# A change to a kernel

A Trainium2 kernel in Tile for eight cores. Each change is traced through the code before it is run; then its result is given, and at the end why.

## The inputs

From the reference program:

~~~python
kernel_name = 'mk_decoder_postln_d1_seqx_r8_a095b8'
~~~

The reference program's inputs, by name, type and shape, before any split over the cores:

~~~text
x: bfloat16 [4, 512, 128]
ctx_1024: bfloat16 [4, 77, 128]
L0_attn_Wq: bfloat16 [128, 128]
L0_attn_bq: bfloat16 [128]
L0_attn_Wk: bfloat16 [128, 128]
L0_attn_bk: bfloat16 [128]
L0_attn_Wv: bfloat16 [128, 128]
L0_attn_bv: bfloat16 [128]
L0_attn_Wpos: bfloat16 [128, 128]
L0_attn_Wf: bfloat16 [128, 128]
L0_attn_bf: bfloat16 [128]
L0_attn_u: bfloat16 [16, 8]
L0_attn_v: bfloat16 [16, 8]
L0_attn_gamma: bfloat16 [128]
L0_attn_beta: bfloat16 [128]
L0_xattn_wq: bfloat16 [128, 128]
L0_xattn_wk: bfloat16 [128, 128]
L0_xattn_wv: bfloat16 [128, 128]
L0_xattn_wo: bfloat16 [128, 128]
L0_xattn_bo: bfloat16 [128]
L0_ffn_Wg: bfloat16 [128, 8]
L0_ffn_bg: bfloat16 [8]
L0_ffn_W1: bfloat16 [8, 128, 512]
L0_ffn_b1: bfloat16 [8, 512]
L0_ffn_W2: bfloat16 [8, 512, 128]
L0_ffn_b2: bfloat16 [8, 128]
~~~

## The kernel

This version passes the check below.

~~~python
import math
import ml_dtypes
import numpy as np
import concourse.bass as bass
import concourse.tile as tile
from concourse import mybir
BF = mybir.dt.bfloat16
F32 = mybir.dt.float32
U16 = mybir.dt.uint16
ACT = mybir.ActivationFunctionType
ALU = mybir.AluOpType
AX = mybir.AxisListType
NPAIR = 46
NR = 2 * NPAIR
NEG = -30000.0
BATCH = ("core_a", "core_b")
def input_shard_spec():
    return {
        "x": (BATCH, None, None),
        "ctx_1024": (BATCH, None, None),
    }
def _tables():
    k = np.arange(64)
    w = 10000.0 ** (-k / 64)
    t = np.arange(-515, 1030).astype(np.float64)
    nlow = 32
    m = NPAIR - (64 - nlow)
    best = None
    for sc in (0.35, 0.4, 0.45, 0.5, 0.55, 0.6):
        wl = np.pi / 1024 * sc * (np.arange(m) + 0.5)
        ts, tc_ = np.sin(np.outer(t, w[64 - nlow:])), np.cos(np.outer(t, w[64 - nlow:]))
        bs, bc = np.sin(np.outer(t, wl)), np.cos(np.outer(t, wl))
        cs = np.linalg.lstsq(bs, ts, rcond=1e-13)[0]
        cc = np.linalg.lstsq(bc, tc_, rcond=1e-13)[0]
        e = max(abs(bs @ cs - ts).max(), abs(bc @ cc - tc_).max())
        if best is None or e < best[0]:
            best = (e, wl, cs, cc)
    _, wl, cs, cc = best
    wall = np.concatenate([w[: 64 - nlow], wl])
    sinc = np.zeros((NPAIR, 64))
    cosc = np.zeros((NPAIR, 64))
    for i in range(64 - nlow):
        sinc[i, i] = cosc[i, i] = 1
    sinc[64 - nlow:, 64 - nlow:] = cs
    cosc[64 - nlow:, 64 - nlow:] = cc
    e1 = np.zeros((NR, 128))
    e1[:NPAIR, 1::2] = cosc
    e1[NPAIR:, 0::2] = sinc
    e2 = np.zeros((NR, 128))
    e2[:NPAIR, 0::2] = -sinc
    e2[NPAIR:, 1::2] = cosc
    et = np.stack([e1.T, e2.T], 1)
    j = np.arange(512)
    tab = lambda mu: np.concatenate([np.cos(np.outer(wall, mu)), np.sin(np.outer(wall, mu))])
    pe = np.zeros((96, 2, 512))
    pe[:NR, 0] = tab(j + 511)
    pe[:NR, 1] = tab(j - 1)
    for t_ in range(3):
        pe[NR + t_, 1, 128 * (t_ + 1)] = 1
    csn = np.zeros((2, NR, 2, 4, 65))
    gc = np.zeros((2, 4, 2, 4, 64))
    mu = np.zeros((2, 128, 4, 64))
    nd = np.zeros((2, 128, 4, 64))
    vm = np.ones((2, 128, 2))
    for s in range(2):
        for t_ in range(4):
            i = 128 * t_ + 64 * s + np.arange(65)
            csn[s, :, 0, t_] = np.concatenate([np.cos(np.outer(wall, i))] * 2)
            csn[s, :, 1, t_] = np.concatenate([np.sin(np.outer(wall, i))] * 2)
            jj = 128 * t_ + np.arange(128)[:, None]
            ii = i[None, :64]
            mu[s, :, t_] = jj > ii
            nd[s, :, t_] = np.where(jj == ii + 1, NEG, 0.0)
            if s == 1 and t_ < 3:
                gc[s, t_, 1, t_, 63] = NEG
    vm[1, 127, 1] = 0
    return et, pe, csn, gc, mu, nd, vm
def kernel(tc, ins, outs):
    nc = tc.nc
    out = outs[0]
    et, pe, csn, gc, mu, nd, vm = _tables()
    bf = lambda a: np.ascontiguousarray(a).astype(ml_dtypes.bfloat16)
    f4 = lambda a: np.ascontiguousarray(a).astype(np.float32)
    def u16(a):
        a = np.ascontiguousarray(a)
        return a.view(np.uint16).reshape(a.shape[0], -1)
    def pad128(a):
        o = np.zeros((128, a.shape[1]), np.uint16)
        o[: a.shape[0]] = a
        return o
    pr_ = np.arange(128)
    hmn = (pr_[:, None] // 8 == np.arange(16)[None, :]).astype(np.float64)
    hm4n = ((pr_[:, None] % 32) // 8 == np.arange(4)[None, :]).astype(np.float64)
    NB = 10
    rowh = np.minimum(np.arange(NB * 128) // 77, 99).reshape(NB, 128)
    h0 = [min(int(rowh[b].min()), 13) for b in range(NB)]
    vxm = np.zeros((128, NB, 3))
    for b in range(NB):
        for a in range(3):
            vxm[:, b, a] = rowh[b] == h0[b] + a
    def blob(items, name):
        pos, c, parts = {}, 0, []
        for n, arr in items:
            pos[n] = (c, c + arr.shape[-1])
            c += arr.shape[-1]
            parts.append(arr)
        return nc.inline_tensor(np.concatenate(parts, -1), name=name), pos, c
    et = et.reshape(128, -1)
    eth = bf(et)
    etl = bf(et - eth.astype(np.float64))
    c_sa, pos_a, n_a = blob((
        ("eth", u16(eth)),
        ("etl", u16(etl)),
        ("idb", u16(bf(np.eye(128)))),
        ("hm", u16(bf(hmn))),
        ("hm4", u16(bf(hm4n))),
        ("vxm", u16(bf(vxm.reshape(128, -1)))),
        ("hmf", u16(f4(hmn))),
        ("hg", u16(f4(pr_[:, None] // 32 == np.arange(4)[None, :]))),
        ("l1", u16(f4(np.stack([pr_ != 127, pr_ == 127], 1)))),
    ), "c_sa")
    c_sb = nc.inline_tensor(f4(np.eye(128)), name="c_sb")
    st2 = lambda fn: np.stack([fn(0), fn(1)])
    c_dy, pos_d, n_d = blob((
        ("cst", st2(lambda s: pad128(u16(f4(csn[s].reshape(NR, -1)))))),
        ("mu", st2(lambda s: mu[s].reshape(128, 256).astype(np.uint16))),
        ("nd", st2(lambda s: u16(bf(nd[s].reshape(128, 256))))),
        ("vm", st2(lambda s: u16(f4(vm[s])))),
    ), "c_dy")
    c_pe = nc.inline_tensor(bf(pe), name="c_pe")
    gq = np.zeros((2, 128 - NR, 16, 512))
    gq[:, 0:4] = gc.reshape(2, 4, 1, 512)
    c_gc = nc.inline_tensor(bf(gq), name="c_gc")
    pid = nc.partition_id()
    par = pid % 2
    SC = 1.0 / math.sqrt(128.0)
    SC2 = 8.0 ** -0.5
    E = mybir.EngineType
    with (
        tc.sbuf_pool(name="sb", bufs=1) as sb,
        tc.sbuf_pool(name="wk", bufs=3) as wk,
        tc.psum_pool(name="ps", bufs=1) as ps,
        tc.manual_schedule(engines={E.PE, E.DVE, E.Activation, E.Pool}),
    ):
        arm = [""]
        def T(shape, dt=BF, name=None):
            return sb.tile(shape, dt, name=arm[0] + name)
        cnt = [0]
        def PB(bank, shape, dt=F32, name="pb"):
            cnt[0] += 1
            return ps.tile(shape, dt, name=f"{name}_{cnt[0]}", offset=2048 * bank)
        W = {}
        def load_w(key, eng=None):
            t = T([128, 128], name="w_" + key)
            (eng or nc.sync).dma_start(out=t[:], in_=ins[key][:, :])
            W[key] = t
        x_sb = T([128, 4, 128], name="x_sb")
        nc.sync.dma_start(out=x_sb[:], in_=ins["x"][0].rearrange("(j p) f -> p j f", p=128))
        sta = T([128, n_a], U16, name="sta")
        nc.sync.dma_start(out=sta[:], in_=c_sa[:, :])
        load_w("L0_attn_Wpos")
        vec = T([128, 8], name="vec")
        col = lambda i, ap: nc.sync.dma_start(out=vec[:, i:i + 1], in_=ap)
        col(0, ins["L0_attn_gamma"][:, None])
        col(1, ins["L0_attn_beta"][:, None])
        load_w("L0_attn_Wk")
        load_w("L0_attn_Wq")
        col(3, ins["L0_attn_bk"][:, None])
        col(2, ins["L0_attn_bq"][:, None])
        load_w("L0_attn_Wv")
        ctx = T([77, 128], name="ctx")
        nc.sync.dma_start(out=ctx[:], in_=ins["ctx_1024"][0])
        load_w("L0_xattn_wk")
        load_w("L0_xattn_wv")
        load_w("L0_xattn_wo")
        load_w("L0_xattn_wq")
        bvc = T([128, 1], name="bvc")
        nc.sync.dma_start(out=bvc[:], in_=ins["L0_attn_bv"][:, None])
        load_w("L0_attn_Wf")
        bfb = T([128, 128], name="bfb")
        nc.sync.dma_start(out=bfb[:], in_=ins["L0_attn_bf"][None, :].to_broadcast([128, 128]))
        idft = T([128, 128], F32, name="idft")
        idf = idft[:]
        dy = T([128, n_d], U16, name="dy")
        nc.gpsimd.dma_start(out=dy[:], in_=c_dy[bass.ds(par, 1)].rearrange("o p c -> p (o c)"))
        nc.gpsimd.dma_start(out=vec[:, 5:6], in_=ins["L0_attn_v"].rearrange("h d -> (h d)")[:, None])
        nc.gpsimd.dma_start(out=vec[:, 4:5], in_=ins["L0_attn_u"].rearrange("h d -> (h d)")[:, None])
        kt = T([128, 2, 4, 512], name="kt")
        nc.gpsimd.dma_start(out=kt[0:96, :, 0], in_=c_pe[:, :, :])
        V = T([128, 4, 16, 9], name="V")
        nc.gpsimd.memset(V[:, :, :, 8:9], 1.0)
        kz = T([128, 1280], name="kz")
        nc.gpsimd.memset(kz[:, 1232:1280], 0.0)
        cr = T([128, 1280], name="cr")
        nc.gpsimd.memset(cr[:, 1232:1280], 0.0)
        G = T([128, 16, 2, 256], name="G")
        nc.gpsimd.dma_start(out=G[NR:128].rearrange("r h k c -> r h (k c)"), in_=c_gc[bass.ds(par, 1)].rearrange("o r h c -> (o r) h c"))
        sl = lambda n, p=128: sta[0:p, pos_a[n][0]:pos_a[n][1]]
        idb = sl("idb").bitcast(BF)
        hm = sl("hm").bitcast(BF)
        hm4 = sl("hm4").bitcast(BF)
        vxm_t = sl("vxm").bitcast(BF).rearrange("p (b a) -> p b a", a=3)
        hmf = sl("hmf").bitcast(F32)
        hg = sl("hg").bitcast(F32)
        l1 = sl("l1").bitcast(F32)
        eth, etl = sl("eth").bitcast(BF), sl("etl").bitcast(BF)
        dl = lambda n, p=128: dy[0:p, pos_d[n][0]:pos_d[n][1]]
        cst = dl("cst", NR).bitcast(F32).rearrange("p (k t c) -> p k t c", k=2, t=4)
        mut = dl("mu")
        ndt = dl("nd").bitcast(BF)
        vmt = dl("vm").bitcast(F32)
        nc.scalar.preload_act_table_set("natural_log_exp_and_others")
        eps = T([128, 1], F32, name="eps")
        nc.vector.memset(eps[:], 1e-5)
        xnT = T([128, 640], name="xnT")
        nc.vector.memset(xnT[:, 512:640], 0.0)
        def ln_rs(mv, rs):
            nc.scalar.activation(rs, mv, ACT.Ln, bias=eps[:], scale=1.0)
            nc.scalar.activation(rs, rs, ACT.Exp, scale=-0.5)
        s6 = T([128, 4, 6], F32, name="ln0_st")
        mv = T([128, 4, 2], F32, name="ln0_mv")
        rs = T([128, 4], F32, name="ln0_rs")
        for j in range(4):
            nc.vector.bn_stats(s6[:, j], x_sb[:, j])
        for j in range(4):
            nc.vector.bn_aggr(mv[:, j], s6[:, j])
        ln_rs(mv[:, :, 1], rs[:])
        vecf = T([128, 8], F32, name="vecf")
        nc.vector.tensor_copy(vecf[:, 0:2], vec[:, 0:2])
        gam, bet, bq, bk, uu, vv = (vecf[:, i:i + 1] for i in range(6))
        xh = T([128, 4, 128], name="xh")
        for j in range(4):
            nc.vector.tensor_scalar(xh[:, j], x_sb[:, j], mv[:, j, 0:1], rs[:, j:j + 1], op0=ALU.subtract, op1=ALU.mult)
        def warm(n, bank=7, cols=512):
            pw = PB(bank, [128, 512], name="pw")
            for _ in range(n):
                nc.tensor.matmul(pw[:, 0:cols], lhsT=idb, rhs=sta[:, 0:cols].bitcast(BF), start=True, stop=True)
        pp = PB(6, [128, 2 * NR], name="pp")
        nc.tensor.matmul(pp[:], lhsT=W["L0_attn_Wpos"][:], rhs=eth, start=True, stop=False)
        nc.tensor.matmul(pp[:], lhsT=W["L0_attn_Wpos"][:], rhs=etl, start=False, stop=True)
        p1 = T([128, 2 * NR], name="p1")
        nc.scalar.copy(p1[:], pp[:])
        pz = [T([128, 2, NR], name=f"pz{h}") for h in range(16)]
        def make_pz(h, eng):
            o = pz[h][:].rearrange("p k r -> p (k r)")
            if eng is nc.scalar:
                nc.scalar.activation(o, p1[:], ACT.Copy, scale=hmf[:, h:h + 1])
            else:
                eng.tensor_scalar(o, p1[:], hmf[:, h:h + 1], None, op0=ALU.mult)
        warm(3)
        pxt = PB(0, [128, 512], BF, name="pxt")
        for j in range(4):
            nc.tensor.transpose(pxt[:, 128 * j:128 * (j + 1)], xh[:, j], idb)
        warm(2)
        for h in (0, 1, 2, 3, 8, 9):
            make_pz(h, nc.scalar)
        nc.vector.tensor_scalar(xnT[:, 0:512], pxt[:], gam, bet, op0=ALU.mult, op1=ALU.add)
        xow = T([128, 4, 66], name="xow")
        off = par * 64
        nc.vector.tensor_copy(xow[:, :, 0:64], xnT[:, bass.ds(off, 512)].rearrange("p (t c) -> p t c", t=4)[:, :, 0:64])
        nc.vector.tensor_copy(xow[:, :, 64:66], xnT[:, bass.ds(off + 64, 512)].rearrange("p (t c) -> p t c", t=4)[:, :, 0:2])
        nc.vector.tensor_copy(vecf[:, 2:4], vec[:, 2:4])
        nc.vector.tensor_copy(vecf[:, 4:6], vec[:, 4:6])
        bqq = T([128, 2], F32, name="bqq")
        nc.vector.tensor_tensor(bqq[:], vecf[:, 4:6], bq.to_broadcast([128, 2]), op=ALU.add)
        pk = PB(2, [128, 512], name="pk")
        nc.tensor.matmul(pk[:], lhsT=W["L0_attn_Wk"][:], rhs=xnT[:, 0:512], start=True, stop=True)
        pq = PB(1, [128, 4, 66], name="pq")
        nc.tensor.matmul(pq[:], lhsT=W["L0_attn_Wq"][:], rhs=xow[:], start=True, stop=True)
        warm(1)
        kT = T([128, 512], name="kT")
        nc.scalar.activation(kT[:], pk[:], ACT.Identity, bias=bk)
        qv = T([128, 4, 66], name="qv")
        nc.vector.tensor_scalar(qv[:], pq[:], bqq[:, 1:2], None, op0=ALU.add)
        qu = T([128, 256], name="qu")
        nc.scalar.activation(qu[:].rearrange("p (t c) -> p t c", t=4), pq[:, :, 0:64], ACT.Identity, bias=bqq[:, 0:1])
        for i in range(2):
            nc.vector.tensor_copy(kt[96:128, i, 0], kT[0:32])
        nc.scalar.activation(G[96:128, 1], qu[0:32, None].to_broadcast([32, 2, 256]), ACT.Copy, scale=hmf[0:32, 1:2])
        for h in (4, 5, 6, 7):
            make_pz(h, nc.gpsimd)
        xo = T([128, 256], name="xo")
        xv = ins["x"][0].rearrange("(t s r i) f -> s t r (i f)", t=4, s=2, i=2)
        nc.gpsimd.dma_start(out=xo[:], in_=xv[bass.ds(par, 1)].rearrange("o t r e -> (o t) r e"))
        for g in range(4):
            if g:
                nc.sync.dma_start(out=kt[0:96, :, g], in_=c_pe[:, :, :])
                nc.sync.dma_start(out=kt[96:128, :, g], in_=kT[32 * g:32 * g + 32][:, None].to_broadcast([32, 2, 512]))
            for h in range(max(2, 4 * g), 4 * g + 4):
                a = 96 + 8 * (h % 4)
                nc.sync.dma_start(out=G[a:a + 8, h], in_=qu[8 * h:8 * h + 8][:, None].to_broadcast([8, 2, 256]))
            if g == 0:
                nc.sync.dma_start(out=idft[:], in_=c_sb[:, :])
        bob = T([128, 128], name="bob")
        nc.sync.dma_start(out=bob[:], in_=ins["L0_xattn_bo"][None, :].to_broadcast([128, 128]))
        wg = T([128, 8], name="wg")
        nc.sync.dma_start(out=wg[:], in_=ins["L0_ffn_Wg"][:, :])
        bgb = T([128, 8], name="bgb")
        nc.sync.dma_start(out=bgb[:], in_=ins["L0_ffn_bg"][None, :].to_broadcast([128, 8]))
        b2 = T([8, 128], name="b2")
        nc.sync.dma_start(out=b2[:], in_=ins["L0_ffn_b2"][:, :])
        w1 = T([128, 8, 512], name="w1")
        w2 = T([128, 8, 4, 128], name="w2")
        for e in range(0, 8, 4):
            nc.sync.dma_start(out=w1[:, e:e + 4], in_=ins["L0_ffn_W1"][e:e + 4].rearrange("e f h -> f e h"))
            nc.sync.dma_start(out=w2[:, e:e + 4], in_=ins["L0_ffn_W2"][e:e + 4].rearrange("e (c p) f -> p e c f", p=128))
        w1l = T([128, 8, 512], name="w1l")
        for e in range(0, 8, 4):
            nc.sync.dma_start(out=w1l[:, e:e + 4].rearrange("p e h -> p (e h)"), in_=ins["L0_ffn_W1"][e:e + 4, 127].rearrange("(o e) h -> o e h", o=1).to_broadcast([128, 4, 512]))
        S = {}
        def extra_mask():
            qx = T([128, 16, 4], name="qx")
            S["qx"] = qx
            nc.vector.tensor_mul(qx[:], qv[:, None, :, 64].to_broadcast([128, 16, 4]), hm[:, :, None].to_broadcast([128, 16, 4]))
        def extra_mm():
            px = PB(5, [NR, 2, 16, 4], name="px")
            S["px"] = px
            for k_ in range(2):
                nc.tensor.matmul(px[:, k_], lhsT=p1[:, NR * k_:NR * (k_ + 1)], rhs=S["qx"][:].rearrange("p h t -> p (h t)"), start=True, stop=True)
        tts = {}
        def stage_g(h, bank=6):
            pg = PB(bank, [NR, 2, 4, 64], name="pg")
            for k_ in range(2):
                nc.tensor.matmul(pg[:, k_], lhsT=pz[h][:, k_], rhs=qv[:, :, 0:64], start=True, stop=True)
            tt = wk.tile([NR, 2, 4, 64], BF, name="tt")
            nc.vector.tensor_mul(tt[:], pg[:], cst[:, :, :, 0:64])
            gu = G[0:NR, h, 1].rearrange("p (t c) -> p t c", t=4)
            nc.gpsimd.tensor_add(gu[:, :, 0:63], tt[:, 0, :, 1:64], tt[:, 1, :, 1:64])
            tts[h] = tt
        def stage_gl(h):
            tt = tts.pop(h)
            gl = G[0:NR, h, 0].rearrange("p (t c) -> p t c", t=4)
            nc.vector.tensor_add(gl, tt[:, 0], tt[:, 1])
        Ps = {}
        def scores(h):
            g = h // 4
            pS = PB(2 * (h % 2), [128, 4, 256], name="pS")
            pU = PB(4, [128, 256], name="pU")
            gl, gu = G[:, h, 0], G[:, h, 1]
            lk = lambda J: kt[:, 0, g, 128 * J:128 * (J + 1)]
            uk = lambda J: kt[:, 1, g, 128 * J:128 * (J + 1)]
            for J in range(4):
                nc.tensor.matmul(pS[:, J, 64 * J:256], lhsT=lk(J), rhs=gl[:, 64 * J:256], start=True, stop=True)
            for J in range(4):
                nc.tensor.matmul(pU[:, 64 * J:64 * J + 64], lhsT=uk(J), rhs=gu[:, 64 * J:64 * J + 64], start=(J == 0), stop=False, skip_group_check=True)
                if J:
                    nc.tensor.matmul(pS[:, J, 0:64 * J], lhsT=uk(J), rhs=gu[:, 0:64 * J], start=True, stop=True)
            nc.tensor.matmul(pU[:], lhsT=idb, rhs=ndt, start=False, stop=True, skip_group_check=True)
            f = pS[:].rearrange("p j i -> p (j i)")
            dmix = bass.AP(f.tensor, f.offset, [f.ap[0], [320, 4], [1, 64]])
            nc.vector.copy_predicated(dmix, mut.rearrange("p (t c) -> p t c", t=4), pU[:].rearrange("p (t c) -> p t c", t=4))
            return pS
        def stage_e(h, pS):
            P = wk.tile([128, 4, 128, 2], BF, name="P", bufs=4)
            nc.scalar.activation(P[:].rearrange("p j n i -> p j (n i)"), pS[:], ACT.Exp, scale=SC)
            Ps[h] = P
        def stage_pv(pO, h, P, tiles=(0, 1)):
            for i in tiles:
                for J in range(4):
                    nc.tensor.matmul(pO[:, i, h], lhsT=P[:, J, :, i], rhs=V[:, J, h], start=(h == 0 and i == 0 and J == 0), stop=False, skip_group_check=True)
        def zero_diag_scores():
            pks = PB(5, [128, 4, 66], name="pks")
            nc.tensor.matmul(pks[:], lhsT=W["L0_attn_Wk"][:], rhs=xow[:], start=True, stop=True)
            zp = T([128, 256], name="zp")
            S["zp"] = zp
            nc.vector.scalar_tensor_tensor(zp[:].rearrange("p (t c) -> p t c", t=4), pks[:, :, 1:65], bk, qu[:].rearrange("p (t c) -> p t c", t=4), op0=ALU.add, op1=ALU.mult)
        def zero_diag_mm():
            pz0 = PB(5, [128, 2, 16], name="pz0")
            zpv = S["zp"][:].rearrange("p (n i) -> p i n", i=2)
            for i in range(2):
                nc.tensor.matmul(pz0[:, i], lhsT=zpv[:, i], rhs=hm, start=True, stop=True)
            return pz0
        def zero_diag_w():
            pz0 = zero_diag_mm()
            w0 = T([128, 2, 16], F32, name="w0")
            S["w0"] = w0
            nc.scalar.activation(w0[:], pz0[:], ACT.Exp, scale=SC)
        def zero_diag_mask():
            w0 = S["w0"]
            nc.gpsimd.tensor_mul(w0[:], w0[:], vmt[:, :, None].to_broadcast([128, 2, 16]))
        def zero_diag_v():
            xsh = T([128, 2, 128], name="xsh")
            for i in range(2):
                nc.gpsimd.tensor_copy(xsh[:, i].rearrange("p (t r) -> p t r", t=4), xow[:, :, 1:65].rearrange("p t (r i) -> p i t r", i=2)[:, i])
            S["xsh"] = xsh
        def zero_diag_wv():
            pvs = PB(5, [128, 2, 128], name="pvs")
            for i in range(2):
                nc.tensor.matmul(pvs[:, i], lhsT=S["xsh"][:, i], rhs=W["L0_attn_Wv"][:], start=True, stop=True)
            vs = T([128, 2, 16, 9], F32, name="vs")
            S["vs"] = vs
            nc.scalar.copy(vs[:, :, :, 0:8], pvs[:].rearrange("p i (h d) -> p i h d", d=8))
        def zero_diag_mul():
            vs = S["vs"]
            wv = T([128, 2, 16, 9], name="wv")
            S["wv"] = wv
            nc.gpsimd.memset(vs[:, :, :, 8:9], 1.0)
            nc.gpsimd.tensor_mul(wv[:], vs[:], S["w0"][:, :, :, None].to_broadcast([128, 2, 16, 9]))
        def zero_diag_acc(pO, wv):
            for i in range(2):
                nc.tensor.matmul(pO[:, i].rearrange("p h d -> p (h d)"), lhsT=idb, rhs=wv[:, i].rearrange("p h d -> p (h d)"), start=False, stop=False, skip_group_check=True)
        xw = T([128, 4, 128], name="xw")
        def xa_w1():
            ptr = PB(5, [128, 2, 128], BF, name="ptr")
            nc.tensor.transpose(ptr[:, 0], W["L0_xattn_wk"][:], idb)
            nc.tensor.transpose(ptr[:, 1, 0:77], ctx[:], idb[0:77, 0:77])
            nc.scalar.copy(xw[:, 0], ptr[:, 0])
            nc.scalar.copy(xw[:, 3, 0:77], ptr[:, 1, 0:77])
        def xa_w2():
            ptr = PB(5, [128, 2, 128], BF, name="ptr")
            nc.tensor.transpose(ptr[:, 0], W["L0_xattn_wv"][:], idb)
            nc.tensor.transpose(ptr[:, 1], W["L0_xattn_wo"][:], idb)
            nc.scalar.copy(xw[:, 1:3], ptr[:, 0:2])
        def xa_rep():
            nc.gpsimd.tensor_copy(cr[:, 0:1232].rearrange("p (h j) -> p h j", j=77), xw[:, 3, None, 0:77].to_broadcast([128, 16, 77]))
        def xa_k():
            pk2 = PB(5, [128, 77], name="pk2")
            nc.tensor.matmul(pk2[:], lhsT=xw[:, 0], rhs=xw[:, 3, 0:77], start=True, stop=True)
            kp = T([128, 4, 77], name="kp")
            S["kp"] = kp
            nc.vector.tensor_mul(kp[:], pk2[:, None].to_broadcast([128, 4, 77]), hm4[:, :, None].to_broadcast([128, 4, 77]))
        wqm = T([128, 4, 128], name="wqm")
        def mask_wq(g):
            nc.gpsimd.tensor_scalar(wqm[:, g], W["L0_xattn_wq"][:], hg[:, g:g + 1], None, op0=ALU.mult)
        def xa_kz(g):
            pkz = PB(5, [128, 308], name="pkz")
            nc.tensor.matmul(pkz[:], lhsT=wqm[:, g], rhs=S["kp"][:].rearrange("p a j -> p (a j)"), start=True, stop=True)
            nc.scalar.copy(kz[:, 308 * g:308 * (g + 1)], pkz[:])
        VX = T([128, NB, 3, 9], name="VX")
        def xa_v():
            pvx = PB(5, [128, NB, 24], name="pvx")
            for b in range(NB):
                nc.tensor.matmul(pvx[:, b], lhsT=cr[:, 128 * b:128 * (b + 1)], rhs=xw[:, 1, 8 * h0[b]:8 * h0[b] + 24], start=True, stop=True)
            nc.vector.tensor_mul(VX[:, :, :, 0:8], pvx[:].rearrange("p b (a d) -> p b a d", d=8), vxm_t[:, :, :, None].to_broadcast([128, NB, 3, 8]))
        xr = T([128, 2, 128], F32, name="xr")
        def bias_rows():
            pbv = PB(5, [128, 128], name="pbv")
            nc.tensor.matmul(pbv[:], lhsT=bvc[:].to_broadcast([128, 128]), rhs=W["L0_attn_Wf"][:], start=True, stop=True)
            bfv = T([128, 128], F32, name="bfv")
            nc.vector.tensor_add(bfv[:], pbv[:], bfb[:])
            nc.gpsimd.tensor_add(xr[:], xo[:].rearrange("p (i f) -> p i f", i=2), bfv[:, None].to_broadcast([128, 2, 128]))
        def w1_rows(e):
            nc.gpsimd.tensor_sub(w1[:, e], w1[:, e], w1l[:, e])
            if e % 4 == 3:
                nc.sync.dma_start(out=w1[127:128, e - 3:e + 1], in_=ins["L0_ffn_b1"][e - 3:e + 1].rearrange("(o e) h -> o e h", o=1))
        wgf = T([128, 8], F32, name="wgf")
        def ffn_prep():
            nc.gpsimd.tensor_copy(VX[:, :, :, 8:9], vxm_t[:, :, :, None])
            nc.gpsimd.tensor_copy(wgf[:], wg[:])
        extra_mask()
        nc.vector.tensor_scalar(G[96:128, 0], qu[0:32, None].to_broadcast([32, 2, 256]), hmf[0:32, 0:1], None, op0=ALU.mult)
        stage_g(0)
        extra_mm()
        tx = T([NR, 2, 16, 4], name="tx")
        nc.vector.tensor_mul(tx[:], S["px"][:], cst[:, :, None, :, 64].to_broadcast([NR, 2, 16, 4]))
        stage_gl(0)
        nc.gpsimd.tensor_add(G[0:NR, :, 1].rearrange("p h (t c) -> p h t c", t=4)[:, :, :, 63], tx[:, 0], tx[:, 1])
        stage_g(1, 7)
        stage_gl(1)
        stage_g(2)
        pO = PB(7, [128, 2, 16, 9], name="pO")
        def values():
            pvv = PB(5, [128, 4, 128], name="pvv")
            for j in range(4):
                nc.tensor.matmul(pvv[:, j], lhsT=xnT[:, 128 * j:128 * (j + 1)], rhs=W["L0_attn_Wv"][:], start=True, stop=True)
            nc.scalar.copy(V[:, :, :, 0:8], pvv[:].rearrange("p j (h d) -> p j h d", d=8))
        act_pz = {0: 10, 1: 11, 2: 12, 3: 13, 7: 14, 8: 15}
        pre = {
            0: [values],
            2: [zero_diag_scores],
            3: [zero_diag_w],
            4: [zero_diag_wv],
            5: [xa_w1],
            6: [xa_w2],
            7: [xa_k, lambda: zero_diag_acc(pO, S["wv"])],
            8: [bias_rows],
            9: [lambda: xa_kz(0)],
            10: [lambda: xa_kz(1)],
            11: [lambda: xa_kz(2)],
            12: [lambda: xa_kz(3)],
            13: [xa_v],
        }
        post = {
            1: [zero_diag_v],
            3: [zero_diag_mask],
            2: [lambda: mask_wq(0)],
            4: [zero_diag_mul],
            5: [lambda: mask_wq(1)],
            6: [xa_rep],
            7: [lambda: mask_wq(2)],
            8: [lambda: mask_wq(3)],
            9: [ffn_prep],
            12: [lambda: w1_rows(0)],
            13: [lambda: w1_rows(1)],
            14: [lambda: w1_rows(2)],
        }
        for h in range(15):
            pS = scores(h)
            if h + 2 < 16:
                stage_gl(h + 2)
            if h + 3 < 16:
                stage_g(h + 3)
            for fn in pre.get(h, ()):
                fn()
            stage_e(h, pS)
            if h in act_pz:
                make_pz(act_pz[h], nc.scalar)
            if h >= 2:
                stage_pv(pO, h - 2, Ps.pop(h - 2))
            for fn in post.get(h, ()):
                fn()
        pS15 = scores(15)
        stage_pv(pO, 13, Ps.pop(13))
        P15 = wk.tile([128, 4, 128, 2], BF, name="P", bufs=4)
        nc.scalar.activation(P15[:].rearrange("p j n i -> p j (n i)"), pS15[:], ACT.Exp, scale=SC)
        for e in range(3, 8):
            w1_rows(e)
        fin = T([128, 2, 128], name="fin")
        recs = T([128, 4, 16], F32, name="recs")
        flag = T([1, 1], mybir.dt.int32, name="flag")
        ones = T([128, 1], name="ones")
        nc.gpsimd.memset(ones[:], 1.0)
        def divide(o, name, r):
            rec = recs[:, r, :, None]
            on = T([128, 16, 8], name=name + "_on")
            nc.vector.reciprocal(rec, o[:, :, 8:9])
            nc.vector.tensor_mul(on[:], o[:, :, 0:8], rec.to_broadcast([128, 16, 8]))
            return on
        def turn(on, name, bank):
            oT = T([128, 128], name=name + "_oT")
            pot = PB(bank, [128, 128], BF, name=name + "_pot")
            nc.tensor.transpose(pot[:], on[:].rearrange("p h d -> p (h d)"), idb)
            nc.scalar.copy(oT[:], pot[:])
            return oT
        def project(oT, Wo, py):
            nc.tensor.matmul(py[:], lhsT=oT[:], rhs=Wo, start=False, stop=True, skip_group_check=True)
        class LN:
            def __init__(self, name, dt=F32, x=None):
                self.x = x if x is not None else T([128, 2, 128], dt, name=name + "_x")
                self.s6 = T([128, 2, 6], F32, name=name + "_st")
                self.mv = T([128, 2, 2], F32, name=name + "_mv")
                self.rs = T([128, 2], F32, name=name + "_rs")
            def stats(self, r, i):
                nc.vector.bn_stats(self.s6[:, i], r)
                nc.vector.bn_aggr(self.mv[:, i], self.s6[:, i])
                ln_rs(self.mv[:, i, 1:2], self.rs[:, i:i + 1])
            def norm(self, r, i):
                nc.vector.tensor_scalar(self.x[:, i], r, self.mv[:, i, 0:1], self.rs[:, i:i + 1], op0=ALU.subtract, op1=ALU.mult)
        def attention_safe():
            vneg = T([128, 2], F32, name="vneg")
            nc.vector.tensor_scalar(vneg[:], vmt, -1.0, 1.0e30, op0=ALU.add, op1=ALU.mult)
            pz0 = zero_diag_mm()
            z0 = T([128, 2, 16], F32, name="z0")
            nc.vector.tensor_mul(z0[:], pz0[:], vmt[:, :, None].to_broadcast([128, 2, 16]))
            nc.vector.tensor_add(z0[:], z0[:], vneg[:, :, None].to_broadcast([128, 2, 16]))
            w0 = T([128, 2, 16], F32, name="w0")
            pO = PB(7, [128, 2, 16, 9], name="pO")
            for h in range(16):
                pS = scores(h)
                raw = wk.tile([128, 4, 128, 2], F32, name="raw", bufs=1)
                nc.vector.tensor_copy(raw[:].rearrange("p j n i -> p j (n i)"), pS[:])
                P = wk.tile([128, 4, 128, 2], BF, name="P", bufs=4)
                for i in range(2):
                    pT = PB(6, [128, 4, 128], name="pT")
                    for J in range(4):
                        nc.tensor.transpose(pT[:, J], raw[:, J, :, i], idf)
                    m = wk.tile([128, 2], F32, name="m", bufs=2)
                    nc.vector.tensor_reduce(m[:, 0:1], pT[:].rearrange("p j k -> p (j k)"), axis=AX.X, op=ALU.max)
                    nc.vector.tensor_max(m[:, 0:1], m[:, 0:1], z0[:, i, h:h + 1])
                    nc.vector.tensor_scalar(m[:, 1:2], m[:, 0:1], -SC, None, op0=ALU.mult)
                    Pq = wk.tile([128, 4, 128], BF, name="Pq", bufs=2)
                    nc.scalar.activation(Pq[:], pT[:], ACT.Exp, bias=m[:, 1:2], scale=SC)
                    nc.scalar.activation(w0[:, i, h:h + 1], z0[:, i, h:h + 1], ACT.Exp, bias=m[:, 1:2], scale=SC)
                    pP = PB(5, [128, 4, 128], BF, name="pP")
                    for J in range(4):
                        nc.tensor.transpose(pP[:, J], Pq[:, J], idb)
                    nc.vector.tensor_copy(P[:, :, :, i], pP[:])
                stage_pv(pO, h, P)
            nc.vector.tensor_mul(w0[:], w0[:], vmt[:, :, None].to_broadcast([128, 2, 16]))
            wv = T([128, 2, 16, 9], name="wv")
            nc.vector.tensor_mul(wv[:], S["vs"][:], w0[:, :, :, None].to_broadcast([128, 2, 16, 9]))
            zero_diag_acc(pO, wv)
            return pO
        def cross_safe(p2, P2, i):
            raw = wk.tile([128, NB, 128], F32, name="raw2", bufs=1)
            nc.vector.tensor_copy(raw[:], p2[:])
            sq = wk.tile([128, NB * 128], F32, name="sq", bufs=1)
            for b in range(NB):
                pT = PB(7 if i == 0 else 0, [128, 128], name="pT")
                nc.tensor.transpose(pT[:], raw[:, b], idf)
                nc.vector.tensor_copy(sq[:, 128 * b:128 * (b + 1)], pT[:])
            sv = sq[:, 0:1232].rearrange("p (h j) -> p h j", j=77)
            m = wk.tile([128, 16], F32, name="m2", bufs=2)
            nc.vector.tensor_reduce(m[:], sv, axis=AX.X, op=ALU.max)
            nc.vector.tensor_sub(sv, sv, m[:, :, None].to_broadcast([128, 16, 77]))
            Pq = wk.tile([128, NB * 128], BF, name="Pq2", bufs=2)
            nc.vector.memset(Pq[:, 1232:1280], 0.0)
            nc.scalar.activation(Pq[:, 0:1232], sq[:, 0:1232], ACT.Exp, scale=SC2)
            for b in range(NB):
                pP = PB(7 if i == 0 else 0, [128, 128], BF, name="pP")
                nc.tensor.transpose(pP[:], Pq[:, 128 * b:128 * (b + 1)], idb)
                nc.vector.tensor_copy(P2[:, i, b], pP[:])
        def rest(pO, last, safe):
            py1 = [PB(b, [128, 128], name="py1") for b in (6, 5)]
            for i in range(2):
                nc.tensor.matmul(py1[i][:], lhsT=idf, rhs=xr[:, i], start=True, stop=False, skip_group_check=True)
            last()
            warm(1, 1)
            on = [divide(pO[:, i], f"a1{i}", i) for i in range(2)]
            oT = [turn(on[i], f"a1{i}", (4, 0)[i]) for i in range(2)]
            ln1 = LN("ln1")
            for i in range(2):
                project(oT[i], W["L0_attn_Wf"][:], py1[i])
                ln1.stats(py1[i][:], i)
            warm(2, 1)
            x1T = T([128, 256], name="x1T")
            x1b = T([128, 2, 128], F32, name="x1b")
            px1 = [PB(b, [128, 128], name="px1") for b in (4, 7)]
            for i in range(2):
                ln1.norm(py1[i][:], i)
                nc.tensor.transpose(px1[i][:], ln1.x[:, i], idf)
                nc.scalar.copy(x1T[:, 128 * i:128 * (i + 1)], px1[i][:])
            for i in range(2):
                nc.vector.tensor_add(x1b[:, i], ln1.x[:, i], bob[:])
            P2 = T([128, 2, NB, 128], name="P2")
            p2 = [PB(0, [128, NB, 128], name="p2"), PB(3, [128, NB, 128], name="p2")]
            pO2 = [PB(6, [128, 16, 9], name="pO2"), PB(7, [128, 16, 9], name="pO2")]
            for i in range(2):
                for b in range(NB):
                    nc.tensor.matmul(p2[i][:, b], lhsT=kz[:, 128 * b:128 * (b + 1)], rhs=x1T[:, 128 * i:128 * (i + 1)], start=True, stop=True)
                if safe:
                    cross_safe(p2[i], P2, i)
                else:
                    nc.scalar.activation(P2[:, i], p2[i][:], ACT.Exp, scale=SC2)
            py2 = []
            on2 = []
            oT2 = []
            for i in range(2):
                for b in range(NB):
                    nc.tensor.matmul(pO2[i][:, h0[b]:h0[b] + 3].rearrange("p a d -> p (a d)"), lhsT=P2[:, i, b], rhs=VX[:, b].rearrange("p a d -> p (a d)"), start=(b == 0), stop=(b == NB - 1), skip_group_check=True)
                py2.append(PB((0, 3)[i], [128, 128], name="py2"))
                nc.tensor.matmul(py2[i][:], lhsT=idf, rhs=x1b[:, i], start=True, stop=False, skip_group_check=True)
                on2.append(divide(pO2[i], f"a2{i}", 2 + i))
                if i == 0:
                    oT2.append(turn(on2[0], "a20", 1))
            ln2 = LN("ln2")
            project(oT2[0], xw[:, 2], py2[0])
            oT2.append(turn(on2[1], "a21", 4))
            ln2.stats(py2[0][:], 0)
            if not safe:
                okm = T([128, 64], F32, name="okm")
                okb = T([128, 64], name="okb")
                rf = recs[:].rearrange("p r h -> p (r h)")
                nc.vector.tensor_scalar(okm[:], rf, 1e30, None, op0=ALU.is_le)
                nc.vector.scalar_tensor_tensor(okb[:], rf, 1e-30, okm[:], op0=ALU.is_ge, op1=ALU.mult)
            project(oT2[1], xw[:, 2], py2[1])
            ln2.stats(py2[1][:], 1)
            warm(3, 2)
            x2T = T([128, 256], name="x2T")
            x2Tf = T([128, 256], F32, name="x2Tf")
            px2 = [PB(b, [128, 128], name="px2") for b in (6, 7)]
            nc.scalar.preload_act_table_set("gelu_apprx_tanh_and_others")
            for i in range(2):
                ln2.norm(py2[i][:], i)
                nc.tensor.transpose(px2[i][:], ln2.x[:, i], idf)
            warm(2, 2, 256)
            for i in range(2):
                nc.vector.tensor_scalar(x2T[:, 128 * i:128 * (i + 1)], px2[i][:], l1[:, 0:1], l1[:, 1:2], op0=ALU.mult, op1=ALU.add)
            for i in range(2):
                nc.vector.tensor_copy(x2Tf[:, 128 * i:128 * (i + 1)], px2[i][:])
            x2 = ln2.x
            acc = T([128, 2, 128], F32, name="acc")
            phs = {}
            hts = {}
            def ffn_up(k):
                e, c2 = k // 2, k % 2
                ph = PB(k % 4, [128, 2, 256], name="ph")
                phs[k] = ph
                for a in range(2):
                    c = 2 * c2 + a
                    nc.tensor.matmul(ph[:, a], lhsT=w1[:, e, 128 * c:128 * (c + 1)], rhs=x2T[:], start=True, stop=True)
            def ffn_act(k):
                ph = phs.pop(k)
                hT = wk.tile([128, 2, 256], BF, name="hT", bufs=6)
                hts[k] = hT
                for t in ((0, 1) if k == 15 else (slice(None),)):
                    v = slice(None) if k < 15 else slice(128 * t, 128 * t + 128)
                    nc.scalar.activation(hT[:, :, v], ph[:, :, v], ACT.Gelu_apprx_tanh)
            pye = {}
            def ffn_down(k, tiles=(0, 1)):
                e, c2 = k // 2, k % 2
                hT = hts[k]
                if c2 == 0:
                    t = PB((6, 7, 4, 5)[e % 4], [128, 2, 128], name="pye") if e < 7 else None
                    pye[e] = [PB(b, [128, 128], name="pye") for b in (7, 0)] if e == 7 else [t[:, i] for i in range(2)]
                py = pye[e]
                for i in tiles:
                    for a in range(2):
                        nc.tensor.matmul(py[i][:] if e == 7 else py[i], lhsT=hT[:, a, 128 * i:128 * (i + 1)], rhs=w2[:, e, 2 * c2 + a], start=(c2 == 0 and a == 0 and (i == 0 or e == 7)), stop=(c2 == 1 and a == 1), skip_group_check=True)
            sel = T([128, 2, 8], F32, name="sel")
            def ffn_acc(e, tiles=(0, 1)):
                py = pye[e]
                for i in tiles:
                    nc.vector.scalar_tensor_tensor(acc[:, i], py[i][:] if e == 7 else py[i], sel[:, i, e:e + 1], (x2 if e == 0 else acc)[:, i], op0=ALU.mult, op1=ALU.add)
            for k in range(2):
                ffn_up(k)
                ffn_act(k)
            pr5 = PB(5, [128, 80], name="plg")
            plg = pr5[:, 0:16].rearrange("p (i e) -> p i e", i=2)
            for i in range(2):
                nc.tensor.matmul(plg[:, i], lhsT=x2Tf[:, 128 * i:128 * (i + 1)], rhs=wgf[:], start=True, stop=True)
            if not safe:
                pok = pr5[0:1, 16:80]
                nc.tensor.matmul(pok, lhsT=ones[:], rhs=okb[:], start=True, stop=True)
            lg = T([128, 2, 8], F32, name="lg")
            nc.vector.tensor_add(lg[:], plg, bgb[:, None].to_broadcast([128, 2, 8]))
            mx = T([128, 2, 8], F32, name="mx")
            for i in range(2):
                nc.vector.max(mx[:, i], lg[:, i])
            ld = T([128, 2, 8], F32, name="ld")
            nc.vector.tensor_sub(ld[:], lg[:], mx[:, :, 0:1].to_broadcast([128, 2, 8]))
            for k in range(2, 4):
                ffn_up(k)
                ffn_act(k)
                if k == 2:
                    th = T([128, 2, 8], F32, name="th")
                    nc.scalar.activation(th[:], ld[:], ACT.Tanh, scale=0.5)
            nc.vector.memset(mx[:, :, 2:8], -3.0e38)
            rp = T([128, 2, 8], F32, name="rp")
            for i in range(2):
                nc.vector.match_replace(rp[:, i], mx[:, i], lg[:, i], 3.0e38)
            msk = T([128, 2, 8], F32, name="msk")
            nc.vector.tensor_scalar(msk[:], rp[:], 2.9e38, None, op0=ALU.is_ge)
            if not safe:
                nok = T([1, 1], F32, name="nok")
                nc.vector.tensor_reduce(nok[:], pok, axis=AX.X, op=ALU.add)
                nc.vector.tensor_scalar(flag[:], nok[:], 8191.5, None, op0=ALU.is_lt)
            pr = T([128, 2, 8], F32, name="pr")
            om = T([128, 2, 8], F32, name="om")
            nc.vector.tensor_scalar(om[:], th[:], -1.0, 1.0, op0=ALU.mult, op1=ALU.add)
            nc.vector.reciprocal(om[:], om[:])
            nc.vector.scalar_tensor_tensor(pr[:], th[:], 1.0, om[:], op0=ALU.add, op1=ALU.mult)
            nc.vector.tensor_mul(sel[:], pr[:], msk[:])
            zz = T([128, 2], F32, name="zz")
            nc.vector.tensor_reduce(zz[:], pr[:], axis=AX.X, op=ALU.add)
            ssum = T([128, 2], F32, name="ssum")
            nc.vector.tensor_reduce(ssum[:], sel[:], axis=AX.X, op=ALU.add)
            den = T([128, 2], F32, name="den")
            nc.vector.scalar_tensor_tensor(den[:], zz[:], 1e-8, ssum[:], op0=ALU.mult, op1=ALU.add)
            rden = T([128, 2], F32, name="rden")
            nc.vector.reciprocal(rden[:], den[:])
            nc.vector.tensor_mul(sel[:], sel[:], rden[:, :, None].to_broadcast([128, 2, 8]))
            ln3 = LN("ln3", BF, fin)
            for k in range(16):
                if k == 15:
                    break
                ffn_down(k)
                if k + 4 < 16:
                    ffn_up(k + 4)
                    ffn_act(k + 4)
                if k % 2:
                    ffn_acc(k // 2)
                if k == 8:
                    selb = T([128, 2, 8], name="selb")
                    nc.vector.tensor_copy(selb[:], sel[:])
                if k == 9:
                    pst = PB(5, [8, 2, 128], BF, name="pst")
                    for i in range(2):
                        nc.tensor.transpose(pst[:, i], selb[:, i], idb)
                    selT = T([8, 2, 128], name="selT")
                    nc.vector.tensor_copy(selT[:], pst[:])
                if k == 11:
                    pb2 = PB(5, [128, 2, 128], name="pb2")
                    for i in range(2):
                        nc.tensor.matmul(pb2[:, i], lhsT=selT[:, i], rhs=b2[:], start=True, stop=True)
                    nc.vector.tensor_add(acc[:], pb2[:], acc[:])
            nc.scalar.preload_act_table_set("natural_log_exp_and_others")
            for i in range(2):
                ffn_down(15, (i,))
                ffn_acc(7, (i,))
                ln3.stats(acc[:, i], i)
            for i in range(2):
                ln3.norm(acc[:, i], i)
        def last_pv():
            stage_pv(pO, 14, Ps.pop(14))
            stage_pv(pO, 15, P15)
        rest(pO, last_pv, False)
        need = nc.values_load(flag[:], min_val=0, max_val=1)
        with tc.If(need > 0, preferred_fallthrough_block=False):
            arm[0] = "safe_"
            rest(attention_safe(), lambda: None, True)
        every = T([128, 8, 256], name="every")
        finf = fin[:].rearrange("p i f -> p (i f)")
        with tc.collective(replica_groups=[list(range(8))], shared_outs=[every[:]], sems=1) as cc:
            (recv,) = cc.sems
            cc.remote_dma_broadcast_einops(every[:], finf, remote_sem=recv, repeat="R p f -> S p R f")
            cc.wait_inc(recv, 16, acquire=[every[:]])
        ov = out.rearrange("b (t s r i) f -> b s t r (i f)", t=4, s=2, i=2)
        for c in range(8):
            eng = nc.gpsimd if c % 2 else nc.sync
            eng.dma_start(out=ov[c // 2, c % 2], in_=every[:, c])
~~~

## The check

Each version is built for the chip and then run in the instruction-level simulator with its race detector on. The run must end, and the outputs must be finite and agree with the reference within bounds. A version can fail by a data race, a semaphore race, a deadlock, NaN or inf, wrong values, a read of memory that it has not written, or a refusal by the build. The simulator fills memory that was never written with NaN and refuses most reads of bytes that still belong to an earlier tile. Tile gives a tile its slot at its first write; tiles of one tag take their slots in the order in which the code first writes them, while other ready work may be reordered; a deadlock over slots is found when the kernel is built.

## Change 1, to the kernel above

~~~diff
--- before.py
+++ after.py
@@ -581,12 +581,13 @@
             nc.vector.tensor_mul(wv[:], S["vs"][:], w0[:, :, :, None].to_broadcast([128, 2, 16, 9]))
             zero_diag_acc(pO, wv)
             return pO
-        def cross_safe(p2, P2, i):
+        def cross_safe(p2s, P2, i):
             raw = wk.tile([128, NB, 128], F32, name="raw2", bufs=1)
-            nc.vector.tensor_copy(raw[:], p2[:])
+            for lo, hi in ((0, 2), (2, 6), (6, NB)):
+                nc.vector.tensor_copy(raw[:, lo:hi], p2s(i, lo, hi))
             sq = wk.tile([128, NB * 128], F32, name="sq", bufs=1)
             for b in range(NB):
-                pT = PB(7 if i == 0 else 0, [128, 128], name="pT")
+                pT = PB(7 if i == 0 else 1, [128, 128], name="pT")
                 nc.tensor.transpose(pT[:], raw[:, b], idf)
                 nc.vector.tensor_copy(sq[:, 128 * b:128 * (b + 1)], pT[:])
             sv = sq[:, 0:1232].rearrange("p (h j) -> p h j", j=77)
@@ -597,7 +598,7 @@
             nc.vector.memset(Pq[:, 1232:1280], 0.0)
             nc.scalar.activation(Pq[:, 0:1232], sq[:, 0:1232], ACT.Exp, scale=SC2)
             for b in range(NB):
-                pP = PB(7 if i == 0 else 0, [128, 128], BF, name="pP")
+                pP = PB(7 if i == 0 else 1, [128, 128], BF, name="pP")
                 nc.tensor.transpose(pP[:], Pq[:, 128 * b:128 * (b + 1)], idb)
                 nc.vector.tensor_copy(P2[:, i, b], pP[:])
         def rest(pO, last, safe):
@@ -623,29 +624,32 @@
             for i in range(2):
                 nc.vector.tensor_add(x1b[:, i], ln1.x[:, i], bob[:])
             P2 = T([128, 2, NB, 128], name="P2")
-            p2 = [PB(0, [128, NB, 128], name="p2"), PB(3, [128, NB, 128], name="p2")]
-            pO2 = [PB(6, [128, 16, 9], name="pO2"), PB(7, [128, 16, 9], name="pO2")]
-            for i in range(2):
-                for b in range(NB):
-                    nc.tensor.matmul(p2[i][:, b], lhsT=kz[:, 128 * b:128 * (b + 1)], rhs=x1T[:, 128 * i:128 * (i + 1)], start=True, stop=True)
+            runs = ((0, 2), (2, 6), (6, NB))
+            p2t = [{lo: PB(3 * i + (2, 0, 1)[n], [128, 4, 128], name="p2") for n, (lo, hi) in enumerate(runs)} for i in range(2)]
+            p2s = lambda i, lo, hi: p2t[i][lo][:, 0:hi - lo]
+            pO2 = [p2t[i][0][:].rearrange("p b n -> p (b n)")[:, 256:400].rearrange("p (h d) -> p h d", d=9) for i in range(2)]
+            py2 = [PB(b, [128, 128], name="py2") for b in (6, 7)]
+            for i in range(2):
+                for lo, hi in runs:
+                    for b in range(lo, hi):
+                        nc.tensor.matmul(p2t[i][lo][:, b - lo], lhsT=kz[:, 128 * b:128 * (b + 1)], rhs=x1T[:, 128 * i:128 * (i + 1)], start=True, stop=True)
+                    if not safe:
+                        nc.scalar.activation(P2[:, i, lo:hi], p2s(i, lo, hi), ACT.Exp, scale=SC2)
                 if safe:
-                    cross_safe(p2[i], P2, i)
-                else:
-                    nc.scalar.activation(P2[:, i], p2[i][:], ACT.Exp, scale=SC2)
-            py2 = []
+                    cross_safe(p2s, P2, i)
+            for i in range(2):
+                nc.tensor.matmul(py2[i][:], lhsT=idf, rhs=x1b[:, i], start=True, stop=False, skip_group_check=True)
             on2 = []
             oT2 = []
             for i in range(2):
                 for b in range(NB):
                     nc.tensor.matmul(pO2[i][:, h0[b]:h0[b] + 3].rearrange("p a d -> p (a d)"), lhsT=P2[:, i, b], rhs=VX[:, b].rearrange("p a d -> p (a d)"), start=(b == 0), stop=(b == NB - 1), skip_group_check=True)
-                py2.append(PB((0, 3)[i], [128, 128], name="py2"))
-                nc.tensor.matmul(py2[i][:], lhsT=idf, rhs=x1b[:, i], start=True, stop=False, skip_group_check=True)
                 on2.append(divide(pO2[i], f"a2{i}", 2 + i))
                 if i == 0:
-                    oT2.append(turn(on2[0], "a20", 1))
+                    oT2.append(turn(on2[0], "a20", 0))
             ln2 = LN("ln2")
             project(oT2[0], xw[:, 2], py2[0])
-            oT2.append(turn(on2[1], "a21", 4))
+            oT2.append(turn(on2[1], "a21", 3))
             ln2.stats(py2[0][:], 0)
             if not safe:
                 okm = T([128, 64], F32, name="okm")
@@ -658,7 +662,7 @@
             warm(3, 2)
             x2T = T([128, 256], name="x2T")
             x2Tf = T([128, 256], F32, name="x2Tf")
-            px2 = [PB(b, [128, 128], name="px2") for b in (6, 7)]
+            px2 = [PB(b, [128, 128], name="px2") for b in (4, 5)]
             nc.scalar.preload_act_table_set("gelu_apprx_tanh_and_others")
             for i in range(2):
                 ln2.norm(py2[i][:], i)
~~~

### Trace

1. Hunks in order.
- `cross_safe` takes a function `p2s` instead of one tile. It fills `raw` by three copies over blocks 0:2, 2:6 and 6:10.
- Its `pT` and its `pP` for i = 1 move from bank 0 to bank 1.
- In `rest`, the two ten-block `p2` tiles become six one-bank tiles `p2t[i][lo]`. `pO2[i]` becomes a view in the (0,2) tile. `py2` is made early in banks 6 and 7. Exp runs once per run, and the `py2` identity matmuls move ahead of the `pO2` loop.
- `turn` for "a20" and "a21" moves to banks 0 and 3.
- `px2` moves from banks 6, 7 to banks 4, 5.

2. Bank arithmetic. `PB(3 * i + (2, 0, 1)[n], [128, 4, 128], ...)` gives, for i = 0, lo 0 in bank 2, lo 2 in bank 0, lo 6 in bank 1. For i = 1 it gives banks 5, 3, 4. Each tile is 4·128·4 = 2048 bytes, exactly one bank. Banks 6 and 7 remain for `py2`, so the eight tiles are disjoint.

3. Run indices. First trip: lo 0, hi 2 writes blocks 0 and 1 as `[:, 0]`, `[:, 1]`. Middle: lo 2, hi 6 writes `[:, 0]` to `[:, 3]`. Last: lo 6, hi 10 writes `[:, 0]` to `[:, 3]`. `p2s` reads `[:, 0:hi - lo]`, that is 2, 4 and 4 blocks, all written. The outputs `P2[:, i, lo:hi]` and `raw[:, lo:hi]` have the same shape and together cover all ten blocks. No unwritten PSUM column is read here.

4. The `pO2` view. The (0,2) tile flattens to 512 columns; 256:400 is 144 = 16·9 columns, viewed as `(h d)` with d = 9. The score blocks 0 and 1 use columns 0:256, so there is no byte overlap. The slice `h0[b]:h0[b] + 3` ends at most at 13 + 3 = 16, and flattening `a d` stays contiguous: 27 columns. `divide` takes `o[:, :, 8:9]`, which an access pattern allows as well as a tile; `divide(pO[:, i], ...)` already passes one.

5. Does the clear made by `start=(b == 0)` spoil anything in bank 2? The Trainium skill's PSUM page says such a matmul clears the written bits of the whole bank in the quadrants it touches, and leaves the data. The score groups in columns 0:256 each opened and closed with `start=True, stop=True`, and none adds afterwards. After the clear, columns 256:400 have clear bits: a block's first write to a column overwrites and later ones add. Only b = 0 has the flag, so partial sums of heads shared by neighbouring blocks survive. Heads 0 to 15 are all reached: rows 0 to 1231 run through heads 0 to 15, and the last view starts at 13. The sums are right.

6. Can that clear or write collide with Exp still reading bank 2? The first `pO2` matmul has `lhsT=P2[:, i, b]` with b = 0, which the activation over lo 0, hi 2 produced. That one activation does all reads of columns 0:256, so the read is over before the matmul can start. In the safe branch the chain is `raw` copy, transpose, `sq`, Exp, transpose, `P2`, longer still. The data dependence closes it, besides Tile's same-bank ordering inside a tile.

7. Predecessors of the six tiles, with per-engine program order under `manual_schedule`. Bank 2 and 3: `pS15`, last read by the `P15` Exp, traced before `rest`. Bank 0: the "a11" `pot`, copied by `turn`. Bank 1: the warm tile. Bank 5: `py1[1]`, last read by `ln1.norm` for i = 1. Bank 4: `px1[0]`, copied into `x1T`. Every last access is traced before the new first write, so Tile's release wait points backwards and no cycle arises.

8. `py2` is made before `cross_safe` writes `pT` in bank 7; is that an ownership error? `py2[1]` is first written by `matmul(py2[i][:], lhsT=idf, ...)`, after both trips of the loop. A tile takes its slot at its first write, so bank 7 goes `px1[1]`, then each `pT` and `pP` of i = 0, then `py2[1]`. Each of those temporaries is copied out by its `tensor_copy` before then. Bank 6 goes `py1[0]` to `py2[0]`; `ln1.norm` for i = 0 came earlier.

9. Safe branch, i = 1, bank 1. `p2t[0][6]` was read only by `raw[:, 6:10]` in the i = 0 call, before i = 1's `pT`. The scores of i = 1 sit in banks 5, 3, 4, and `pO2[0]` in bank 2 has not begun. Bank 1 is free. `raw` and `sq` have one buffer; their second use waits for i = 0's transposes and reads, all earlier in the code.

10. Does `py2`'s open group survive until `project`? It starts in bank 6 and bank 7 with `stop=False`. Until `project(oT2[i], ...)` the TensorE writes go to `pO2` (2, 5), `pot` (0, 3) and `warm(3, 2)` (2). None touches 6 or 7, so the bits stay set and `start=False` adds onto the `x1b` seed. `x1b` is complete, since its two additions precede.

11. `turn` banks. "a20" writes bank 0, last read by Exp of run 2:6 for i = 0 (or the `raw` copy). The transpose follows `divide(pO2[0])`, which follows all ten `pO2` matmuls, including blocks 2 to 5. "a21" in bank 3 likewise follows the i = 1 blocks. Each is one 256-byte-wide bf16 output in its own tile, legal for a transpose.

12. `warm(3, 2)` overwrites bank 2, which holds `pO2[0]`. Its only readers are the reciprocal and multiply in `divide`, both traced earlier, and the release covers the whole `p2t[0][0]` tile. No later line reads `pO2[0]`; `okm` reads `recs` in SBUF.

13. `px2` in banks 4, 5. Bank 4 held `p2t[1][6]`, read by Exp; bank 5 held `pO2[1]`, read by `divide`, before. `x2T` and `x2Tf` then read `px2`. Next owners: `pr5` in bank 5 is first written by a matmul that needs `x2Tf`, after the copy; `pye` e = 2 takes bank 4 much later. `pye` e = 0 and 1 take banks 6, 7, whose `py2` readers were `ln2.stats` and `ln2.norm`, traced earlier. `ph` banks 0 to 3 follow `pot`, the warm tiles and `p2t[0][6]`, all read or finished by then.

14. Engines and names. Exp reads PSUM on ScalarE and writes bf16 SBUF; the vector copies read one PSUM input. `runs`, `p2t` and `p2s` are bound before use, and `cross_safe` gets `p2s` as an argument with `i`, `lo`, `hi` in the right order. Exp of one run may overlap TensorE on the next run, but in another bank, which the PSUM page permits.

15. Forecast: no fault was found. The riskiest access is `pO2` sharing a bank with the scores of blocks 0 and 1; `lhsT=P2[:, i, b]` at b = 0 orders it after the only reader, and the closed score groups make the bit clear harmless. The change should pass.

Verdict before the run: it passes the check (chance of passing: 91 in 100).

### Result

The version passed the check.

## Why change 1 passed

A near version deadlocked:

~~~text
concourse.bass_interp.DeadlockException: Deadlock detected!
Tile pT_247_2471 (needed by I-2472, InstMatmult from kernel.py::590) is waiting for a slot of tag 'offset=0 bytes=2048 bufs=1 align_bytes=32' of pool 'ps' (bufs=1); live tiles on the bytes of that tag's free slots: p2_223_2375.
If tiles on the same bytes must be live at the same time, give one of them other bytes, for example with offset= or a larger ring window.
Core 0, ins I-2473, InstTensorCopy from kernel.py::591 deadlocked waiting for instruction I-2472, InstMatmult from kernel.py::590 to complete in instruction I-2473
[cut]
~~~

From that version to this one (the hunks that bear on the fault; one other is left out):

~~~diff
--- before.py
+++ after.py
@@ -582,10 +582,11 @@
             zero_diag_acc(pO, wv)
             return pO
-        def cross_safe(p2, P2, i):
+        def cross_safe(p2s, P2, i):
             raw = wk.tile([128, NB, 128], F32, name="raw2", bufs=1)
-            nc.vector.tensor_copy(raw[:], p2)
+            for lo, hi in ((0, 2), (2, 6), (6, NB)):
+                nc.vector.tensor_copy(raw[:, lo:hi], p2s(i, lo, hi))
             sq = wk.tile([128, NB * 128], F32, name="sq", bufs=1)
             for b in range(NB):
-                pT = PB(7 if i == 0 else 0, [128, 128], name="pT")
+                pT = PB(7 if i == 0 else 1, [128, 128], name="pT")
                 nc.tensor.transpose(pT[:], raw[:, b], idf)
                 nc.vector.tensor_copy(sq[:, 128 * b:128 * (b + 1)], pT[:])
@@ -598,5 +599,5 @@
             nc.scalar.activation(Pq[:, 0:1232], sq[:, 0:1232], ACT.Exp, scale=SC2)
             for b in range(NB):
-                pP = PB(7 if i == 0 else 0, [128, 128], BF, name="pP")
+                pP = PB(7 if i == 0 else 1, [128, 128], BF, name="pP")
                 nc.tensor.transpose(pP[:], Pq[:, 128 * b:128 * (b + 1)], idb)
                 nc.vector.tensor_copy(P2[:, i, b], pP[:])
@@ -624,16 +625,17 @@
                 nc.vector.tensor_add(x1b[:, i], ln1.x[:, i], bob[:])
             P2 = T([128, 2, NB, 128], name="P2")
-            p2f = [PB(3 * i, [128, 1536], name="p2") for i in range(2)]
-            p2 = [t[:, 0:1280].rearrange("p (b n) -> p b n", b=NB) for t in p2f]
-            pO2 = [t[:, 1280:1424].rearrange("p (h d) -> p h d", d=9) for t in p2f]
+            runs = ((0, 2), (2, 6), (6, NB))
+            p2t = [{lo: PB(3 * i + (2, 0, 1)[n], [128, 4, 128], name="p2") for n, (lo, hi) in enumerate(runs)} for i in range(2)]
+            p2s = lambda i, lo, hi: p2t[i][lo][:, 0:hi - lo]
+            pO2 = [p2t[i][0][:].rearrange("p b n -> p (b n)")[:, 256:400].rearrange("p (h d) -> p h d", d=9) for i in range(2)]
             py2 = [PB(b, [128, 128], name="py2") for b in (6, 7)]
             for i in range(2):
-                for lo, hi in ((0, 4), (4, NB)):
+                for lo, hi in runs:
                     for b in range(lo, hi):
-                        nc.tensor.matmul(p2[i][:, b], lhsT=kz[:, 128 * b:128 * (b + 1)], rhs=x1T[:, 128 * i:128 * (i + 1)], start=True, stop=True)
+                        nc.tensor.matmul(p2t[i][lo][:, b - lo], lhsT=kz[:, 128 * b:128 * (b + 1)], rhs=x1T[:, 128 * i:128 * (i + 1)], start=True, stop=True)
                     if not safe:
-                        nc.scalar.activation(P2[:, i, lo:hi], p2[i][:, lo:hi], ACT.Exp, scale=SC2)
+                        nc.scalar.activation(P2[:, i, lo:hi], p2s(i, lo, hi), ACT.Exp, scale=SC2)
                 if safe:
-                    cross_safe(p2[i], P2, i)
+                    cross_safe(p2s, P2, i)
             for i in range(2):
                 nc.tensor.matmul(py2[i][:], lhsT=idf, rhs=x1b[:, i], start=True, stop=False, skip_group_check=True)
~~~

The place most easily broken is the safe branch, where `pT` for i = 1 takes a bank that the i = 0 scores used while `pO2[0]` has yet to be written.

The near version held the scores and `pO2[0]` in one tile, `PB(3 * i, [128, 1536], name="p2")`. That is 6144 bytes, banks 0 to 2 for i = 0. `pO2[0]` was its columns 1280:1424, written and read by `divide` only after both `cross_safe` calls, so the whole tile stayed live. `pT` in bank 0 had to wait for it, while the instructions that would end its life are traced later. The message names `pT_247_2471`, a slot at `offset=0`, and live `p2_223_2375`. That is the i = 0 tile: `PB` numbers 223 to 226 go to two `p2` and two `py2`, 227 to 246 to the ten `pT` and ten `pP` of i = 0, so 247 is the first `pT` of i = 1.

Here `p2t` gives every run its own one-bank tile, and only `p2t[0][0]` in bank 2 lives on for `pO2[0]`. `PB(7 if i == 0 else 1, ...)` puts the `pT` and `pP` of i = 1 in bank 1, whose `p2t[0][6]` ended with the i = 0 copy into `raw[:, 6:10]`. By the code, bank 0 would be free by then too (not run).

In the passing kernel `pO2` had its own tiles in banks 6 and 7, so `p2` ended with its copy.

The rule, from the message: a tile holds all its bytes until its last access, and a new tile on them waits.

On a chip. No chip run of this version is shown, and a pass in the simulator leaves that open.

The trace in hindsight. The forecast was right. Step 9 decided it: `p2t[0][6]` has no access after the copy into `raw[:, 6:10]`, and `pO2[0]` sits in bank 2, so bank 1 is free for i = 1. Step 15 named the shared bank of `pO2` and the scores as riskiest; the near run shows that the bank chosen for `pT` beside a live tile was the sharper place.

Step 10 has one false part: it lists "`warm(3, 2)` (2)" among the TensorE writes "Until `project`", but `warm(3, 2)` is traced after both `project` calls. The conclusion stands, since `pO2` and `pot` alone leave banks 6 and 7 untouched. Steps 7 and 13 name some owners for the first call of `rest` only: in the safe call banks 2 and 3 follow the head-15 `pS` of `attention_safe`, last read by the copy into its `raw`, and `ph` in bank 1 follows the last `pP` of i = 1; both are read earlier in the code, so the conclusions hold.

The pass settles the slot order in both branches at build. No step rested on left-out lines.

To carry over. When a later output is placed in the unused columns of a tile, count that tile as live on all its bytes until the output's last read. Check every temporary placed on those bytes in between, in the rarely taken branch as well.
